# A change to a kernel

A Trainium2 kernel in raw Bass. Each change is traced through the code before it is run; then its result is given, and at the end why.

## The inputs

From the reference program:

~~~python
kernel_name = 'mk_adj_preln_d1_adj_r2_5d7581'
_drawn_inputs = setup_inputs
def setup_inputs(seed: int=0):
    np.random.seed(seed)
    _w = jnp.asarray
    def _rec_inputs():
        import jax
        import jax.numpy as jnp
        _gk = jax.random.key(seed)
        x = 7.22e-05 + 1 * jax.random.normal(jax.random.fold_in(_gk, 1), (64, 128, 512), jnp.float32)
        _a = jax.random.bernoulli(jax.random.fold_in(_gk, 2), 0.03125, (128, 128))
        _a = jnp.logical_or(_a, jnp.swapaxes(_a, -1, -2))
        _a = jnp.logical_or(_a, jnp.eye(128, dtype=bool))
        _af = _a.astype(jnp.float32)
        _af = _af * jax.random.uniform(jax.random.fold_in(_gk, 3), (128, 128), jnp.float32, 0.05, 0.108252)
        adj = _af
        return (x, adj)
    x, adj = _rec_inputs()
    def _L0_gnn_setup():
        import jax, jax.numpy as jnp
        import numpy as np
        def _ada_gcn(xn, weight, bias):
            N, B, L = xn.shape
            x_norm = xn / jnp.maximum(jnp.linalg.norm(xn, axis=-1, keepdims=True), 1e-12)
            mean_sim = jnp.einsum('nbl,mbl->nm', x_norm, x_norm) / B
            k = max(int(N * 0.3), 1)
            _, idx = jax.lax.top_k(mean_sim, k + 1)
            rows = jnp.arange(N)[:, None]
            non_self = idx != rows
            order = jnp.cumsum(non_self.astype(jnp.int32), axis=1) - 1
            keep = non_self & (order < k)
            mask = jnp.zeros((N, N), dtype=bool).at[jnp.broadcast_to(rows, idx.shape), idx].set(keep)
            A = jnp.where(mask, mean_sim, jnp.zeros((), mean_sim.dtype))
            deg = A.sum(axis=0)
            dinv = jnp.where(deg > 0, jax.lax.rsqrt(deg), jnp.zeros((), deg.dtype))
            An = dinv[:, None] * A * dinv[None, :]
            xw = jnp.einsum('nbl,lo->nbo', xn, weight)
            out = jnp.einsum('sd,sbl->dbl', An, xw) + bias
            return out
        key = jax.random.key(seed)
        k1, k2 = jax.random.split(key)
        B, L, N = (32, 128, 512)
        x = jax.random.normal(k1, (B, L, N), dtype=jnp.float32)
        limit = float(np.sqrt(6.0 / (L + L)))
        weight = jax.random.uniform(k2, (L, L), dtype=jnp.float32, minval=-limit, maxval=limit)
        bias = jnp.zeros((L,), dtype=jnp.float32)
        return {'x': x, 'weight': weight, 'bias': bias}
    _L0_gnn_all = _L0_gnn_setup()
    _L0_gnn_in = {k: v for k, v in _L0_gnn_all.items() if k in ('bias',)}
    del _L0_gnn_all
    return {'x': x, 'adj': adj, 'L0_gnn_bias': _L0_gnn_in['bias']}
def setup_inputs(seed=0):
    import zlib
    import numpy as np
    out = dict(_drawn_inputs(seed))
    spreads = {'L0_gnn_bias': (0.0, 0.1)}
    factors = {}
    for name, (base, spread) in spreads.items():
        noise = np.random.default_rng([zlib.crc32(name.encode()), seed]).standard_normal(out[name].shape)
        drawn = base * np.exp(spread * noise) if base else spread * noise
        out[name] = jnp.asarray(drawn.astype(out[name].dtype))
    for name, factor in factors.items():
        out[name] = (out[name] * factor).astype(out[name].dtype)
    return out
~~~

## The kernel

This version passes the check below. Parts that the changes do not touch are left out, as marked.

~~~python
import math
import concourse.bass as bass
from concourse import mybir
from contextlib import ExitStack
def normal_quantile(share):
    low, high = -8.0, 8.0
    for _ in range(60):
        z = (low + high) / 2
        if (1.0 + math.erf(z / math.sqrt(2.0))) / 2 < share:
            low = z
        else:
            high = z
    return (low + high) / 2
def adaptive_gcn_block(nc: bass.Bass, x: bass.AP, adj: bass.AP, bias: bass.AP, out: bass.AP):
    f32, f16, bf16, i32 = mybir.dt.float32, mybir.dt.float16, mybir.dt.bfloat16, mybir.dt.int32
    ALU = mybir.AluOpType
    ACT = mybir.ActivationFunctionType
    AX_X = mybir.AxisListType.X
    B, L, N = x.shape
    P = 128
    NC = N // P
    G = 2
    NS = 4
    NG = B // G
    LEAD = 3
    NQ = G * NC + G
    TOP = max(int(N * 0.3), 1)
    EPS = 1e-5
    XN_SCALE = 2.0 ** 14
    SIM_SCALE = 1.0 / (XN_SCALE * XN_SCALE * B)
    W_SCALE = 2.0 ** 13
    XW_SCALE = 2.0 ** 3
    NORM_SCALE = XW_SCALE / (XN_SCALE * W_SCALE)
    DINV_SCALE = 2.0 ** 6
    TOP_BIT = 29
    PICK = 16
    GOAL = TOP - PICK // 2
    QUANTILE = normal_quantile(1.0 - GOAL / (N - 1))
    DENSITY = N * math.exp(-QUANTILE * QUANTILE / 2) / math.sqrt(2 * math.pi)
    GAINS = (0.9, 0.8, 0.7)
    SEGS = 4
    EARLY = 20
    EARLY_FLAG, EARLY_KEPT, EARLY_DEG, EARLY_ROW = 15, 14, 17, 18
    MIX_BANKS = 4
    x_v = x.rearrange("(g j) l n -> g l j n", j=G)
    out_v = out.rearrange("(g j) l n -> g l j n", j=G)
    ctx = ExitStack()
    with ctx:
        def sb(name, shape, dt=f32):
            return ctx.enter_context(nc.sbuf_tensor(name, shape, dt))
        def pb(name):
            return ctx.enter_context(nc.psum_tensor(name, [P, N], f32))
        def sem(name):
            return ctx.enter_context(nc.semaphore(name))
        parts = sb("parts", [P, B, 2, N], f16)
        x_ring = sb("x_ring", [P, NS, G, N])
        h_ring = sb("h_ring", [P, NS, G, N])
        squares = sb("squares", [P, 4, N])
        squares_lo = sb("squares_lo", [P, 4, N], f16)
        wide = sb("wide", [P, 4, N])
        sim = sb("sim", [P, NC, N])
        an_hi = sb("an_hi", [P, NC, N], f16)
        an_lo = sb("an_lo", [P, NC, N], f16)
        ident = sb("ident", [P, P])
        ones = sb("ones", [P, 1])
        ones_hi = sb("ones_hi", [P, 1], bf16)
        ones_lo = sb("ones_lo", [P, 1], f16)
# ... lines 68 to 91 left out
        piece_largest = sb("piece_largest", [P, NC, SEGS, 8])
        piece_least = sb("piece_least", [P, NC])
        missed = sb("missed", [P, NC])
        largest = sb("largest", [P, NC, PICK])
        one_hot = sb("one_hot", [P, NC, PICK - 1])
        picked = sb("picked", [P, 2, NC, PICK - 1])
        value = sb("value", [P, 2, NC])
        unsure = sb("unsure", [P, NC + 1])
        unsure_rows = sb("unsure_rows", [1, 1], i32)
# ... lines 101 to 107 left out
        adjacency = h_ring[:, 0:2].rearrange("p s g n -> p (s g) n")
# ... lines 109 to 115 left out
        an_scale = sb("an_scale", [P, 1])
# ... lines 117 to 119 left out
        small = pb("small")
# ... lines 121 to 140 left out
        lo_ready = sem("lo_ready")
        dve_step = sem("dve_step")
        norm_scaled = sem("norm_scaled")
        gram_done = sem("gram_done")
        w_max_ready = sem("w_max_ready")
        w_row_ready = sem("w_row_ready")
        w_split_ready = sem("w_split_ready")
        act_evac = sem("act_evac")
        dve_evac = sem("dve_evac")
        turned = sem("turned")
        sim_full = sem("sim_full")
        sim_ready = sem("sim_ready")
        row_std_ready = sem("row_std_ready")
        unsure_ready = sem("unsure_ready")
        unsure_summed = sem("unsure_summed")
        redo_step = sem("redo_step")
        kept_first = sem("kept_first")
        kept_split = sem("kept_split")
        kept = sem("kept")
        row_means = sem("row_means")
        deg_summed = sem("deg_summed")
        deg_taken = sem("deg_taken")
        deg_root_ready = sem("deg_root_ready")
        dinv_ready = sem("dinv_ready")
        dinv_row_ready = sem("dinv_row_ready")
        an_wide = sem("an_wide")
        an_hi_ready = sem("an_hi_ready")
        an_ready = sem("an_ready")
        scale_ready = sem("scale_ready")
        xw_ready = sem("xw_ready")
        xw_wide = sem("xw_wide")
        xw_hi = sem("xw_hi")
        xw_lo = sem("xw_lo")
        x_again = [sem(f"x_again{i}") for i in range(NS)]
        mixed = sem("mixed")
        scaled = sem("scaled")
        added = sem("added")
        stored = [sem(f"stored{i}") for i in range(NS)]
        def upper_half(t, k):
            return t[:, k].bitcast(bf16).rearrange("p (n h) -> p n h", h=2)[:, :, 1]
        block = ctx.enter_context(nc.Block())
        @block.sync
        def _(sp):
            def load(g, slot):
                sp.dma_start(x_ring[:, slot], x_v[g]).then_inc(x_loaded[slot], 16)
            load(0, 0)
            sp.dma_start(w[:], adj).then_inc(s_w_in, 16)
            sp.dma_start(bias_t[:], bias.rearrange("(l a) -> l a", a=1)).then_inc(s_w_in, 16)
            for slot in range(1, NS):
                load(slot, slot)
            with sp.Fori(1, NG // NS) as p:
                for slot in range(NS):
                    g = p * NS + slot
                    sp.wait_ge(h_ready, (g - NS + 1) * G)
                    load(g, slot)
            def load_again(g, slot):
                sp.dma_start(x_ring[:, slot], x_v[g]).then_inc(x_again[slot], 16)
# ... lines 198 to 200 left out
            def store(g, slot):
                sp.wait_ge(added, (g + 1) * G)
                sp.dma_start(out_v[g], h_ring[:, slot]).then_inc(stored[slot], 16)
# ... lines 204 to 212 left out
        def _(pool):
# ... lines 214 to 217 left out
            nc.gpsimd.iota(order[:], pattern=[[1, PICK]], base=1, channel_multiplier=0,
                           allow_small_or_imprecise_dtypes=True)
            def first_half(q, i):
                if 0 <= i - 1 < NG:
# ... lines 222 to 233 left out
                if LEAD <= i - 1 < NG + LEAD:
                    pool.wait_ge(inv_ready, q)
                    nc.gpsimd.tensor_tensor(
                        node_norm[:, bass.ds((q - 1 - LEAD) * G, G), :].rearrange("p b c -> p (b c)"),
                        power[:, (i - 1) % 4, 0:G * NC], inv[:, (i - 1) % NS, 0:G * NC],
                        ALU.mult).then_inc(norm_kept, 1)
            for q in range(1, 5):
                first_half(q, q)
# ... lines 242 to 254 left out
            def xw_lo_part(b, k):
                pool.wait_ge(xw_hi, b + 1)
                nc.gpsimd.tensor_tensor(parts[:, b, 1, :], wide[:, k], parts[:, b, 0, :],
                                        ALU.subtract).then_inc(xw_lo, 1)
            def add_x(b, i):
                u, j = (i // G) % NS, i % G
                if j == 0:
                    pool.wait_ge(x_again[u], (b - u * G) * 2 + 16)
                pool.wait_ge(scaled, b + 1)
                y = h_ring[:, u, j, :]
                nc.gpsimd.tensor_tensor(y, y, x_ring[:, u, j, :], ALU.add).then_inc(added, 1)
            for b in range(EARLY):
                if b == EARLY_KEPT:
                    for i in range(2):
                        pool.wait_ge(kept_first, i + 1)
                        nc.gpsimd.tensor_tensor(adjacency_lo[:, i], adjacency[:, i], upper_half(adjacency, i),
                                                ALU.subtract).then_inc(kept_split, 1)
# ... lines 272 to 281 left out
        def _(act):
            act.wait_ge(s_memset, 1)
            def first_half(q, i):
                def relu(j):
                    b, u = (q - 1) * G + j, (i - 1) % NS
                    if j == 0:
                        act.wait_ge(ln_ready, q)
                    if i - 1 >= NS:
                        act.wait_ge(wide_ready, b + 1 - NS * G)
                    nc.scalar.activation(h_ring[:, u, j], x_ring[:, u, j], ACT.Relu, bias=shift[:, u, j:j + 1],
                                         scale=inv[:, u, G * NC + j:G * NC + j + 1]).then_inc(h_ready, 1)
                def square(j):
                    b, u = (q - 1) * G + j, (i - 1) % NS
                    act.wait_ge(h_ready, b + 1)
                    if i - 1 >= 2:
                        act.wait_ge(summed, b - 3)
                    nc.scalar.activation(squares[:, (u * G + j) % 4], h_ring[:, u, j],
                                         ACT.Square).then_inc(square_ready, 1)
                def hi_part(j):
                    b = (q - 4) * G + j
                    act.wait_ge(wide_ready, b + 1)
                    nc.scalar.activation(parts[:, b, 0, :], wide[:, ((i - 4) * G + j) % 4],
                                         ACT.Copy).then_inc(hi_ready, 1)
                new, old = 0 <= i - 1 < NG, 0 <= i - 4 < NG
                if new:
                    relu(0)
                if i < NG + LEAD:
                    act.wait_ge(power_ready, q + 1)
                    nc.scalar.activation(root[:, i % 2], power[:, i % 4], ACT.Sqrt).then_inc(root_ready, 1)
                if new:
# ... lines 312 to 316 left out
                    square(1)
                if old:
                    hi_part(1)
            for q in range(5):
                first_half(q, q)
            with act.Fori(5, 33, 4) as q:
                for i in range(5, 9):
                    first_half(q + (i - 5), i)
            for q in range(33, NG + 4):
                first_half(q, q)
            act.wait_ge(gram_done, 1)
            nc.scalar.activation(squares[:, 3], cross[:], ACT.Copy,
                                 scale=SIM_SCALE).then_inc(act_evac, 1)
            nc.scalar.activation(sim[:, 0, P:N], gram[0][:, P:N], ACT.Copy, scale=SIM_SCALE).then_inc(act_evac, 1)
            act.wait_ge(row_means, 1)
            nc.scalar.activation(row_std[:], row_mean[:, :, 1], ACT.Sqrt).then_inc(row_std_ready, 1)
            act.wait_ge(norm_scaled, 1)
            def early_scale(b):
                act.wait_ge(xw_ready, b + 1)
                if b >= 4:
                    act.wait_ge(xw_lo, b - 3)
                for c in range(NC):
                    last = nc.scalar.activation(wide[:, b % 4, c * P:(c + 1) * P], bank[b % 2][:, c * P:(c + 1) * P],
                                                ACT.Copy, scale=node_norm[:, b, c:c + 1])
                last.then_inc(xw_wide, 1)
            def xw_hi_part(b, k):
                act.wait_ge(xw_wide, b + 1)
                nc.scalar.activation(parts[:, b, 0, :], wide[:, k], ACT.Copy).then_inc(xw_hi, 1)
            early_scale(0)
            for b in range(1, EARLY):
                if b == EARLY_DEG:
                    act.wait_ge(deg_taken, 1)
                    nc.scalar.activation(deg_root[:], deg[:], ACT.Sqrt).then_inc(deg_root_ready, 1)
                early_scale(b)
                xw_hi_part(b - 1, (b - 1) % 4)
            xw_hi_part(EARLY - 1, (EARLY - 1) % 4)
            act.wait_ge(scale_ready, 1)
            for c in range(NC):
                act.wait_ge(an_wide, c + 1)
                nc.scalar.activation(an_hi[:, c], sim[:, c], ACT.Copy, scale=an_scale[:]).then_inc(an_hi_ready, 1)
            def scale_and_bias(b, i):
                u, j = (i // G) % NS, i % G
                if i >= NS * G and j == 0:
                    act.wait_ge(stored[u], (b - u * G) * 2)
                act.wait_ge(mixed, b + 1)
                nc.scalar.activation(h_ring[:, u, j], gram[i % MIX_BANKS][:], ACT.Identity,
                                     bias=bias_t[:], scale=out_scale[:]).then_inc(scaled, 1)
            def second_half(b, i):
                if i + EARLY < B:
                    xw_hi_part(b + EARLY, (i + EARLY) % 4)
                scale_and_bias(b, i)
            for b in range(8):
                second_half(b, b)
            with act.Fori(1, 5) as p:
                for i in range(8, 16):
                    second_half(p * 8 + (i - 8), i)
            for b in range(40, B):
                second_half(b, b)
        @block.vector
        def _(dve):
            def rsqrt_newton(v, approx_root, t, result, sems, count):
                def first():
                    nc.vector.reciprocal(t[:, 0], approx_root).then_inc(sems[0], 1)
                def second():
                    dve.wait_ge(sems[0], count)
                    nc.vector.scalar_tensor_tensor(out=t[:, 1], in0=v, scalar=-0.5, in1=t[:, 0],
                                                   op0=ALU.mult, op1=ALU.mult).then_inc(sems[1], 1)
                def third():
                    dve.wait_ge(sems[1], count)
                    nc.vector.tensor_tensor(t[:, 2], t[:, 1], t[:, 0], ALU.mult).then_inc(sems[2], 1)
                def fourth():
                    dve.wait_ge(sems[2], count)
                    return nc.vector.scalar_tensor_tensor(out=result, in0=t[:, 2], scalar=1.5, in1=t[:, 0],
                                                          op0=ALU.add, op1=ALU.mult)
                return first, second, third, fourth
            def bn_stats(q, i, j):
                if j == 0:
                    dve.wait_ge(x_loaded[i % NS], load_count(q, i))
                return nc.vector.bn_stats(stats[:, i % 2, j], x_ring[:, i % NS, j])
            def load_count(q, i):
                return (q - i % NS) * (16 // NS) + 16
            def first_half(q, i):
# ... lines 399 to 401 left out
                def unit_vectors(j):
                    b, u = (q - 4) * G + j, (i - 4) % NS
                    dve.wait_ge(bcast_ready, b + 1)
                    if i - 4 >= 2:
                        dve.wait_ge(lo_ready, b - 3)
                    nc.vector.scalar_tensor_tensor(out=wide[:, (u * G + j) % 4], in0=h_ring[:, u, j], scalar=XN_SCALE,
                                                   in1=bank[j][:], op0=ALU.mult, op1=ALU.mult).then_inc(wide_ready, 1)
                live = i < NG + LEAD
                if 0 <= i - 2 < NG:
# ... lines 411 to 450 left out
                if i < NG:
                    nc.vector.scalar_tensor_tensor(out=shift[:, i % NS], in0=mean_var[:, i % 4, :, 0], scalar=-1.0,
                                                   in1=inv[:, i % NS, var_cols], op0=ALU.mult,
                                                   op1=ALU.mult).then_inc(ln_ready, 1)
                if i + 1 < NG:
                    for j in range(G):
# ... lines 457 to 462 left out
            nc.vector.tensor_reduce(w_t[:, 0:1], w[:], axis=AX_X, op=ALU.max,
                                    apply_absolute_value=True).then_inc(w_max_ready, 1)
            dve.wait_ge(w_row_ready, 1)
            nc.vector.reduce_max(w_t[:, 1:2], bank[1][:, 0:P], AX_X).then_inc(dve_step, 1)
            dve.wait_ge(dve_step, 1)
            nc.vector.tensor_scalar_max(w_t[:, 2:3], w_t[:, 1:2], 2.0 ** -100).then_inc(dve_step, 1)
            dve.wait_ge(dve_step, 2)
            nc.vector.tensor_single_scalar(w_top[:].bitcast(i32), w_t[:, 2:3].bitcast(i32), 0x7F800000,
                                           ALU.bitwise_and).then_inc(dve_step, 1)
            dve.wait_ge(dve_step, 3)
            nc.vector.reciprocal(w_t[:, 3:4], w_top[:]).then_inc(dve_step, 1)
            dve.wait_ge(dve_step, 4)
            nc.vector.tensor_scalar(w[:], w[:], w_t[:, 3:4], W_SCALE, ALU.mult, ALU.mult).then_inc(dve_step, 1)
            dve.wait_ge(dve_step, 5)
            nc.vector.tensor_copy(w_hi[:], w[:]).then_inc(dve_step, 1)
            dve.wait_ge(dve_step, 6)
            nc.vector.tensor_tensor(w_lo[:], w[:], w_hi[:], ALU.subtract).then_inc(w_split_ready, 1)
            at = 6
# ... lines 481 to 492 left out
            for q in range(30, NG + 4):
                first_half(q, q)
            def step(ins):
                nonlocal at
                at += 1
                ins.then_inc(dve_step, 1)
                dve.wait_ge(dve_step, at)
            dve.wait_ge(gram_done, 1)
            for i in range(1, NC - 1):
# ... lines 502 to 517 left out
            nc.vector.tensor_copy(sim[:, 1, 0:P], bank[1][:, 0:P])
            nc.vector.tensor_copy(sim[:, 2, 0:2 * P], bank[1][:, P:3 * P]).then_inc(sim_full, 1)
            dve.wait_ge(sim_full, 1)
            sample = ((P, N), (2 * P, N), (0, 2 * P), (0, 3 * P))
            for i in range(NC):
                last = nc.vector.bn_stats(row_stats[:, i], sim[:, i, sample[i][0]:sample[i][1]])
            step(last)
            for i in range(NC):
                last = nc.vector.bn_aggr(row_mean[:, i], row_stats[:, i])
# ... lines 527 to 529 left out
            nc.vector.tensor_scalar_mul(per_count[:], row_std[:], 1.0 / DENSITY)
            step(nc.vector.scalar_tensor_tensor(out=theta[:], in0=row_std[:], scalar=QUANTILE, in1=row_mean[:, :, 0],
                                                op0=ALU.mult, op1=ALU.add))
            def count_reaching(to, thresholds):
                for i in range(NC):
                    last = nc.vector.tensor_scalar(an_hi[:, i], sim[:, i], thresholds[:, i:i + 1], None,
                                                   ALU.is_ge, ALU.add, accum_out=to[:, i:i + 1])
                return last
            for gain in GAINS:
                step(count_reaching(count, theta))
                step(nc.vector.scalar_tensor_tensor(out=move[:], in0=count[:], scalar=-float(GOAL), in1=per_count[:],
                                                    op0=ALU.add, op1=ALU.mult))
                step(nc.vector.scalar_tensor_tensor(out=theta[:], in0=move[:], scalar=gain, in1=theta[:],
                                                    op0=ALU.mult, op1=ALU.add))
            count_reaching(count, theta)
            for i in range(NC):
                last = nc.vector.scalar_tensor_tensor(out=under[:, i], in0=sim[:, i], scalar=theta[:, i:i + 1],
                                                      in1=sim[:, i], op0=ALU.is_lt, op1=ALU.mult)
            step(last)
            for i in range(NC):
                for k in range(SEGS):
                    last = nc.vector.max(piece_largest[:, i, k], under[:, i, k * (N // SEGS):(k + 1) * (N // SEGS)])
            step(last)
            pieces = piece_largest[:].rearrange("p c k e -> p c (k e)")
            nc.vector.tensor_reduce(piece_least[:], piece_largest[:, :, :, 7], axis=AX_X, op=ALU.max)
            for i in range(NC):
                last = nc.vector.max(largest[:, i, 0:8], pieces[:, i])
            step(last)
            for i in range(NC):
                last = nc.vector.match_replace(pieces[:, i], largest[:, i, 0:8], pieces[:, i], -2.0)
            step(last)
            nc.vector.tensor_scalar(rank_wanted[:], count[:], -1.0, float(TOP), ALU.mult, ALU.add)
            for i in range(NC):
                last = nc.vector.max(largest[:, i, 8:16], pieces[:, i])
            step(last)
            step(nc.vector.tensor_tensor(one_hot[:], order[:, 0:PICK - 1].unsqueeze(1).to_broadcast([P, NC, PICK - 1]),
                                         rank_wanted[:].unsqueeze(2).to_broadcast([P, NC, PICK - 1]), ALU.is_equal))
            nc.vector.tensor_tensor(picked[:, 0], one_hot[:], largest[:, :, 0:PICK - 1], ALU.mult)
            step(nc.vector.tensor_tensor(picked[:, 1], one_hot[:], largest[:, :, 1:PICK], ALU.mult))
            step(nc.vector.reduce_sum(value[:].rearrange("p a c -> p (a c)"),
                                      picked[:].rearrange("p a c k -> p (a c) k"), AX_X))
            step(nc.vector.tensor_tensor(missed[:], piece_least[:], value[:, 1], ALU.max))
            step(nc.vector.tensor_tensor(unsure[:, 0:NC], missed[:], value[:, 0], ALU.is_ge))
            nc.vector.reduce_max(unsure[:, NC:NC + 1], unsure[:, 0:NC], AX_X).then_inc(unsure_ready, 1)
            for i in range(NC):
                last = nc.vector.scalar_tensor_tensor(out=adjacency[:, i], in0=sim[:, i], scalar=value[:, 0, i:i + 1],
                                                      in1=sim[:, i], op0=ALU.is_ge,
                                                      op1=ALU.mult).then_inc(kept_first, 1)
            def split_kept(i):
                return nc.vector.tensor_tensor(adjacency_lo[:, i], adjacency[:, i], upper_half(adjacency, i),
                                               ALU.subtract)
            for i in (2, 3):
                dve.wait_ge(kept_first, i + 1)
                last = split_kept(i)
            step(last)
            dve.wait_ge(kept_split, 2)
            dve.wait_ge(unsure_summed, 1)
            step(nc.vector.tensor_copy(unsure_rows[:], small[0:1, 0:1]))
            redo = [0]
            def redo_wait(ins):
                redo[0] += 1
                ins.then_inc(redo_step, 1)
                dve.wait_ge(redo_step, redo[0])
            again = dve.value_load(unsure_rows[0:1, 0:1], min_val=0, max_val=P)
            with dve.If(again > 0):
                nc.vector.memset(best[:], 0)
                redo_wait(nc.vector.memset(bit[:], 1 << TOP_BIT))
                SEARCH = 5
                with dve.Fori(0, TOP_BIT + 1) as it:
                    start = it * SEARCH + redo[0]
                    nc.vector.tensor_tensor(cand[:], best[:], bit[:], ALU.bitwise_or).then_inc(redo_step, 1)
                    dve.wait_ge(redo_step, start + 1)
                    count_reaching(count, cand[:].bitcast(f32)).then_inc(redo_step, 1)
                    dve.wait_ge(redo_step, start + 2)
                    nc.vector.scalar_tensor_tensor(out=keep_bit[:], in0=count[:], scalar=float(TOP), in1=bit[:],
                                                   op0=ALU.is_ge, op1=ALU.mult).then_inc(redo_step, 1)
                    dve.wait_ge(redo_step, start + 3)
                    nc.vector.tensor_tensor(best[:], best[:], keep_bit[:], ALU.bitwise_or).then_inc(redo_step, 1)
                    nc.vector.tensor_single_scalar(bit[:], bit[:], 1, ALU.logical_shift_right).then_inc(redo_step, 1)
                    dve.wait_ge(redo_step, start + 5)
                redo[0] += (TOP_BIT + 1) * SEARCH
                for i in range(NC):
                    best_f = best[:, i:i + 1].bitcast(f32)
                    nc.vector.tensor_scalar(above[:, 0], sim[:, i], best_f, None, ALU.is_gt, ALU.add,
                                            accum_out=count[:, i:i + 1])
                    redo_wait(nc.vector.tensor_scalar(equal[:, 0], sim[:, i], best_f, None, ALU.is_equal))
                    nc.vector.tensor_scalar(need[:, i:i + 1], count[:, i:i + 1], -1.0, float(TOP), ALU.mult, ALU.add)
                    redo_wait(nc.vector.tensor_tensor_scan(rank[:, 0], equal[:, 0], zeros[:], 0.0, ALU.add, ALU.add))
                    redo_wait(nc.vector.scalar_tensor_tensor(out=equal[:, 0], in0=rank[:, 0], scalar=need[:, i:i + 1],
                                                             in1=equal[:, 0], op0=ALU.is_le, op1=ALU.mult))
                    redo_wait(nc.vector.tensor_tensor(above[:, 0], above[:, 0], equal[:, 0], ALU.add))
                    redo_wait(nc.vector.tensor_tensor(adjacency[:, i], sim[:, i], above[:, 0], ALU.mult))
                    redo_wait(split_kept(i))
            nc.vector.engine_nop().then_inc(kept, 1)
            dve.wait_ge(deg_summed, 1)
            nc.vector.tensor_scalar_max(deg[:], small[:, 0:NC], 2.0 ** -100).then_inc(deg_taken, 1)
            dve.wait_ge(deg_root_ready, 1)
            newton = rsqrt_newton(deg[:], deg_root[:], deg_t, deg_t[:, 3], (newton_a, newton_b, newton_c), NG + LEAD + 1)
            for part in newton[:3]:
                part()
            step(newton[3]())
            nc.vector.scalar_tensor_tensor(out=dinv[:], in0=deg[:], scalar=2.0 ** -100, in1=deg_t[:, 3],
                                           op0=ALU.is_gt, op1=ALU.mult).then_inc(dinv_ready, 1)
            dve.wait_ge(dinv_row_ready, 1)
            step(nc.vector.reduce_max(d_top[:, 0:1], small[:], AX_X))
            def an(i):
                nc.vector.scalar_tensor_tensor(out=sim[:, i], in0=adjacency[:, i], scalar=dinv[:, i:i + 1],
                                               in1=small[:], op0=ALU.mult, op1=ALU.mult).then_inc(an_wide, 1)
            an(0)
            step(nc.vector.tensor_scalar_max(d_top[:, 1:2], d_top[:, 0:1], 2.0 ** -5))
            step(nc.vector.tensor_single_scalar(d_top[:, 2:3].bitcast(i32), d_top[:, 1:2].bitcast(i32), 0x7F800000,
                                                ALU.bitwise_and))
            step(nc.vector.reciprocal(d_top[:, 3:4], d_top[:, 2:3]))
            nc.vector.tensor_scalar(an_scale[:], d_top[:, 3:4], d_top[:, 3:4], DINV_SCALE * DINV_SCALE,
                                    ALU.mult, ALU.mult).then_inc(scale_ready, 1)
            an(1)
            step(nc.vector.tensor_scalar(out_scale[:], d_top[:, 2:3], d_top[:, 2:3], w_top[:], ALU.mult, ALU.mult))
            step(nc.vector.tensor_scalar_mul(out_scale[:], out_scale[:], 1.0 / (XW_SCALE * DINV_SCALE * DINV_SCALE)))
            for i in range(NC):
                if i + 2 < NC:
                    an(i + 2)
                dve.wait_ge(an_hi_ready, i + 1)
                nc.vector.scalar_tensor_tensor(out=an_lo[:, i], in0=sim[:, i], scalar=an_scale[:], in1=an_hi[:, i],
                                               op0=ALU.mult, op1=ALU.subtract).then_inc(an_ready, 1)
            def scale_by_norm(b, i):
                dve.wait_ge(xw_ready, b + 1)
                dve.wait_ge(xw_lo, b - 3)
                nc.vector.tensor_tensor(
                    wide[:, i % 4].rearrange("p (c l) -> p c l", c=NC), bank[i % 2][:].rearrange("p (c l) -> p c l", c=NC),
                    node_norm[:, b, :].unsqueeze(2).to_broadcast([P, NC, P]), ALU.mult).then_inc(xw_wide, 1)
            with dve.Fori(EARLY // 4, B // 4) as p:
                for i in range(4):
                    scale_by_norm(p * 4 + i, i)
        @block.tensor
        def _(pe):
            pe.wait_ge(s_memset, 1)
            for t in gram + [cross]:
                nc.tensor.matmul(t[:], zeros[:, 0:P], zeros[:], start=True, stop=False, skip_group_check=True)
            pe.wait_ge(s_const, 2)
            pe.wait_ge(w_max_ready, 1)
            nc.tensor.matmul(bank[1][:, 0:P], w_t[:, 0:1].to_broadcast([P, P]), ident[:], is_transpose=True,
                             start=True, stop=True).then_inc(w_row_ready, 1)
            def first_half(q, i):
                def broadcast(j):
                    b, r = (q - 4) * G + j, (i - 1) % NS
                    if j == 0:
                        pe.wait_ge(inv_ready, q)
                    if i - 4 >= 1:
                        pe.wait_ge(wide_ready, b - 1)
                    elif j == 1:
                        pe.wait_ge(w_split_ready, 1)
                    for c in range(NC):
                        k = j * NC + c
# ... lines 683 to 685 left out
                def sum_squares(j):
                    b, k = (q - 2) * G + j, ((i - 2) * G + j) % 4
                    if j == 0 and i - 2 >= 1:
                        pe.wait_ge(power_ready, q - 2 + LEAD)
                    pe.wait_ge(square_split[j], q - 1)
                    upper = upper_half(squares, k)
                    for c in range(NC):
                        at = small[:, j * NC + c:j * NC + c + 1]
                        nodes = slice(c * P, (c + 1) * P)
                        nc.tensor.matmul(at, upper[:, nodes], ones_hi[:], start=True, stop=False)
                        last = nc.tensor.matmul(at, squares_lo[:, k, nodes], ones_lo[:], start=False, stop=True)
                    last.then_inc(summed, 1)
                for j in range(G):
# ... lines 699 to 705 left out
            def gram_step(b, final):
                pe.wait_ge(lo_ready, b + 1)
                for i in range(NC):
                    own = slice(i * P, (i + 1) * P)
                    hi_i, lo_i = parts[:, b, 0, own], parts[:, b, 1, own]
                    nc.tensor.matmul(gram[i][:, i * P:N], hi_i, parts[:, b, 0, i * P:N],
                                     start=False, stop=final and i == NC - 1, skip_group_check=True)
                    last = nc.tensor.matmul(cross[:, own], hi_i, lo_i, start=False, stop=final, skip_group_check=True)
                    if i < NC - 1:
                        right = slice((i + 1) * P, N)
                        nc.tensor.matmul(gram[i][:, right], hi_i, parts[:, b, 1, right],
                                         start=False, stop=False, skip_group_check=True)
                        nc.tensor.matmul(gram[i][:, right], lo_i, parts[:, b, 0, right],
                                         start=False, stop=final, skip_group_check=True)
                if final:
                    last.then_inc(gram_done, 1)
            for q in range(2, 5):
                first_half(q, q)
            with pe.Fori(5, 33, 4) as q:
                for i in range(5, 9):
                    first_half(q + (i - 5), i)
            for q in range(33, NG + 5):
                first_half(q, q)
            pe.wait_ge(act_evac, 1)
            for i in range(NC):
                last = nc.tensor.transpose(small[:, i * P:(i + 1) * P], diag_half[:, i], ident[:])
            last.then_inc(turned, 1)
            pe.wait_ge(act_evac, 2)
            pe.wait_ge(dve_evac, 1)
            for k, (i, j) in enumerate(((0, 3), (1, 3), (2, 3))):
                nc.tensor.transpose(bank[0][:, k * P:(k + 1) * P], sim[:, i, j * P:(j + 1) * P], ident[:])
            for k, (i, j) in enumerate(((0, 1), (0, 2), (1, 2))):
                last = nc.tensor.transpose(bank[1][:, k * P:(k + 1) * P], sim[:, i, j * P:(j + 1) * P], ident[:])
            last.then_inc(turned, 1)
            pe.wait_ge(w_split_ready, 1)
            pe.wait_ge(sim_full, 1)
            def project(b, i):
                if i >= 2:
                    pe.wait_ge(xw_wide, b - 1)
                for c in range(NC):
                    to = bank[i % 2][:, c * P:(c + 1) * P]
                    nodes = slice(c * P, (c + 1) * P)
                    nc.tensor.matmul(to, parts[:, b, 0, nodes], w_hi[:], start=True, stop=False)
                    nc.tensor.matmul(to, parts[:, b, 0, nodes], w_lo[:], start=False, stop=False)
                    last = nc.tensor.matmul(to, parts[:, b, 1, nodes], w_hi[:], start=False, stop=True)
                last.then_inc(xw_ready, 1)
            for b in range(EARLY_FLAG):
                project(b, b)
            pe.wait_ge(unsure_ready, 1)
            nc.tensor.matmul(small[0:1, 0:1], unsure[:, NC:NC + 1], ones[:], start=True,
                             stop=True).then_inc(unsure_summed, 1)
            for b in range(EARLY_FLAG, EARLY_DEG):
                project(b, b)
            pe.wait_ge(kept, 1)
            for d in range(NC):
                for c in range(NC):
                    nodes = slice(d * P, (d + 1) * P)
                    nc.tensor.matmul(small[:, d:d + 1], upper_half(adjacency, c)[:, nodes], ones_hi[:],
                                     start=c == 0, stop=False)
                    last = nc.tensor.matmul(small[:, d:d + 1], adjacency_lo[:, c, nodes], ones_lo[:],
                                            start=False, stop=c == NC - 1)
            last.then_inc(deg_summed, 1)
            for b in range(EARLY_DEG, EARLY_ROW):
                project(b, b)
            pe.wait_ge(dinv_ready, 1)
            for c in range(NC):
                last = nc.tensor.matmul(small[:, c * P:(c + 1) * P], dinv[:, c:c + 1].to_broadcast([P, P]), ident[:],
                                        is_transpose=True, start=True, stop=True)
            last.then_inc(dinv_row_ready, 1)
            for b in range(EARLY_ROW, EARLY):
                project(b, b)
            def mix(b, i):
                to = gram[i % MIX_BANKS]
                if i >= MIX_BANKS:
                    pe.wait_ge(scaled, b + 1 - MIX_BANKS)
                pe.wait_ge(xw_lo, b + 1)
                for c in range(NC):
                    if i == 0:
                        pe.wait_ge(an_ready, c + 1)
                    cols = slice(c * P, (c + 1) * P)
                    nc.tensor.matmul(to[:], parts[:, b, 0, cols], an_hi[:, c], start=c == 0, stop=False)
                    nc.tensor.matmul(to[:], parts[:, b, 0, cols], an_lo[:, c], start=False, stop=False)
                    last = nc.tensor.matmul(to[:], parts[:, b, 1, cols], an_hi[:, c], start=False, stop=c == NC - 1)
                last.then_inc(mixed, 1)
            def second_half(b, i):
                if i + EARLY < B:
                    project(b + EARLY, i + EARLY)
                mix(b, i)
            for b in range(4):
                second_half(b, b)
            with pe.Fori(1, (B - EARLY) // 4) as p:
                for i in range(4, 8):
                    second_half(p * 4 + (i - 4), i)
            with pe.Fori((B - EARLY) // 4, B // 4) as p:
                for i in range(B - EARLY, B - EARLY + 4):
                    mix(p * 4 + (i - (B - EARLY)), i)
_INS = ['x', 'adj', 'L0_gnn_bias']
_OUTS = [((64, 128, 512), 'float32')]
def kernel(**inputs):
    import numpy as _np
    import concourse.bacc as _bacc
    from concourse import mybir as _mybir
    from concourse.bass_utils import run_bass_kernel_spmd as _run
    nc = _bacc.Bacc("TRN2", target_bir_lowering=False, num_devices=1)
    arrays, args = {}, []
    for name in _INS:
        a = _np.ascontiguousarray(inputs[name])
        arrays[f"in_{name}_dram"] = a
        args.append(nc.dram_tensor(f"in_{name}_dram", a.shape, _mybir.dt.from_np(a.dtype), kind="ExternalInput").ap())
    for i, (shape, dtype) in enumerate(_OUTS):
        dt = _mybir.dt.from_np(_np.dtype(dtype))
        args.append(nc.dram_tensor(f"out_{i}_dram", shape, dt, kind="ExternalOutput").ap())
# ... lines 818 to 821 left out
~~~

## The check

Each version is built for the chip and then run in the instruction-level simulator with its race detector on. The run must end, and the outputs must be finite and agree with the reference within bounds. A version can fail by a data race, a semaphore race, a deadlock, NaN or inf, wrong values, a read of memory that it has not written, or a refusal by the build. The simulator fills memory that was never written with NaN and refuses most reads of bytes that still belong to an earlier tile.

## Change 1, to the kernel above

~~~diff
--- before.py
+++ after.py
@@ -40,7 +40,8 @@
     GAINS = (0.9, 0.8, 0.7)
     SEGS = 4
     EARLY = 20
-    EARLY_FLAG, EARLY_KEPT, EARLY_DEG, EARLY_ROW = 15, 14, 17, 18
+    EARLY_FLAG, EARLY_KEPT, EARLY_DEG, EARLY_ROW = 15, 14, 17, 17
+    EARLY_AN = 18
     MIX_BANKS = 4
     x_v = x.rearrange("(g j) l n -> g l j n", j=G)
     out_v = out.rearrange("(g j) l n -> g l j n", j=G)
@@ -347,13 +348,15 @@
                 if b == EARLY_DEG:
                     act.wait_ge(deg_taken, 1)
                     nc.scalar.activation(deg_root[:], deg[:], ACT.Sqrt).then_inc(deg_root_ready, 1)
+                if b == EARLY_AN:
+                    act.wait_ge(scale_ready, 1)
+                    for c in range(NC):
+                        act.wait_ge(an_wide, c + 1)
+                        nc.scalar.activation(an_hi[:, c], sim[:, c], ACT.Copy,
+                                             scale=an_scale[:]).then_inc(an_hi_ready, 1)
                 early_scale(b)
                 xw_hi_part(b - 1, (b - 1) % 4)
             xw_hi_part(EARLY - 1, (EARLY - 1) % 4)
-            act.wait_ge(scale_ready, 1)
-            for c in range(NC):
-                act.wait_ge(an_wide, c + 1)
-                nc.scalar.activation(an_hi[:, c], sim[:, c], ACT.Copy, scale=an_scale[:]).then_inc(an_hi_ready, 1)
             def scale_and_bias(b, i):
                 u, j = (i // G) % NS, i % G
                 if i >= NS * G and j == 0:
@@ -568,29 +571,37 @@
             step(nc.vector.tensor_tensor(picked[:, 1], one_hot[:], largest[:, :, 1:PICK], ALU.mult))
             step(nc.vector.reduce_sum(value[:].rearrange("p a c -> p (a c)"),
                                       picked[:].rearrange("p a c k -> p (a c) k"), AX_X))
-            step(nc.vector.tensor_tensor(missed[:], piece_least[:], value[:, 1], ALU.max))
-            step(nc.vector.tensor_tensor(unsure[:, 0:NC], missed[:], value[:, 0], ALU.is_ge))
+            def keep(i):
+                nc.vector.scalar_tensor_tensor(out=adjacency[:, i], in0=sim[:, i], scalar=value[:, 0, i:i + 1],
+                                               in1=sim[:, i], op0=ALU.is_ge, op1=ALU.mult).then_inc(kept_first, 1)
+            nc.vector.tensor_tensor(missed[:], piece_least[:], value[:, 1], ALU.max).then_inc(dve_step, 1)
+            keep(0)
+            dve.wait_ge(dve_step, at + 1)
+            nc.vector.tensor_tensor(unsure[:, 0:NC], missed[:], value[:, 0], ALU.is_ge).then_inc(dve_step, 1)
+            keep(1)
+            dve.wait_ge(dve_step, at + 2)
             nc.vector.reduce_max(unsure[:, NC:NC + 1], unsure[:, 0:NC], AX_X).then_inc(unsure_ready, 1)
-            for i in range(NC):
-                last = nc.vector.scalar_tensor_tensor(out=adjacency[:, i], in0=sim[:, i], scalar=value[:, 0, i:i + 1],
-                                                      in1=sim[:, i], op0=ALU.is_ge,
-                                                      op1=ALU.mult).then_inc(kept_first, 1)
+            at += 2
+            for i in range(2, NC):
+                keep(i)
             def split_kept(i):
                 return nc.vector.tensor_tensor(adjacency_lo[:, i], adjacency[:, i], upper_half(adjacency, i),
                                                ALU.subtract)
+            dve.wait_ge(unsure_summed, 1)
+            step(nc.vector.tensor_copy(unsure_rows[:], small[0:1, 0:1]))
             for i in (2, 3):
                 dve.wait_ge(kept_first, i + 1)
                 last = split_kept(i)
-            step(last)
+            last.then_inc(dve_step, 1)
+            at += 1
+            again = dve.value_load(unsure_rows[0:1, 0:1], min_val=0, max_val=P)
+            dve.wait_ge(dve_step, at)
             dve.wait_ge(kept_split, 2)
-            dve.wait_ge(unsure_summed, 1)
-            step(nc.vector.tensor_copy(unsure_rows[:], small[0:1, 0:1]))
             redo = [0]
             def redo_wait(ins):
                 redo[0] += 1
                 ins.then_inc(redo_step, 1)
                 dve.wait_ge(redo_step, redo[0])
-            again = dve.value_load(unsure_rows[0:1, 0:1], min_val=0, max_val=P)
             with dve.If(again > 0):
                 nc.vector.memset(best[:], 0)
                 redo_wait(nc.vector.memset(bit[:], 1 << TOP_BIT))
@@ -788,9 +799,9 @@
                     last = nc.tensor.matmul(to[:], parts[:, b, 1, cols], an_hi[:, c], start=False, stop=c == NC - 1)
                 last.then_inc(mixed, 1)
             def second_half(b, i):
+                mix(b, i)
                 if i + EARLY < B:
                     project(b + EARLY, i + EARLY)
-                mix(b, i)
             for b in range(4):
                 second_half(b, b)
             with pe.Fori(1, (B - EARLY) // 4) as p:
~~~

### Trace

1. The hunks, in order.
   - Constants: EARLY_ROW goes 18 to 17, and EARLY_AN = 18 is new.
   - ACT: the `scale_ready` / `an_wide` / `an_hi` block moves from after the early loop to b == 18, before `early_scale(18)`. It touches an_hi, sim, an_scale and an_hi_ready.
   - DVE: `keep(0)` and `keep(1)` are interleaved with the missed/unsure ops. The `unsure_rows` copy and `value_load` move ahead of the kept_split wait. This touches adjacency, unsure, small, dve_step and kept_first.
   - PE: `second_half` issues `mix(b, i)` before `project(b + EARLY, ...)`. It touches the gram banks, bank[0..1], xw_ready and mixed.

2. EARLY_ROW = 17. PE runs project 0..16, waits `kept`, and sums the degrees. `range(17, 17)` is empty, so it then waits `dinv_ready`. Does that need project(17)? DVE's dinv needs `deg_root_ready`, which ACT gives at b == 17 before `early_scale(17)`. ACT gets there after `early_scale(16)` (xw_ready 17, from project(16)) and `xw_hi_part(15)`. There is no cycle. The transposes into small follow `dinv_ready`, which DVE issues after `deg_taken`, so small's degree columns have already been read.

3. ACT block at b == 18, checked for a hang. ACT has issued `early_scale(17)`, which needs xw_ready 18 from project(17), issued after the row transposes that need only dinv_ready. It then waits `scale_ready`. DVE reaches that after `dinv_row_ready`, an(0) and the d_top steps. For c = 0 and 1, an_wide 1 and 2 come from an(0) and an(1). For c = 2, an(2) is issued before DVE waits `an_hi_ready` 1. For c = 3, an(3) is issued before the wait for 2. The exchange closes.

4. Bytes of an_hi. Its earlier writer is `count_reaching` on DVE, used as a scratch output, also inside the If. The instructions that follow wait through dve_step or redo_step, and `scale_ready` comes much later. ACT's write therefore follows, and PE reads only after an_ready. This closes.

5. DVE bookkeeping. Let at = A after the reduce_sum step. The missed op makes dve_step A+1, and `dve.wait_ge(dve_step, at + 1)` follows keep(0). The unsure op makes A+2 and is waited with `at + 2` before reduce_max; then `at += 2`. keep reads value, which the reduce_sum step covers. kept_first still counts 1..4 in the order i = 0..3, so Pool's waits for 1 and 2 and DVE's for 3 and 4 mean the same slices.

6. The moved flag read. `unsure_summed` comes from PE after project(14), which needs xw_wide 13. That needs `early_scale(12)` and xw_lo 9. Pool's stop at b == 14 waits kept_first 1 and 2, already issued by DVE. No hang arises. The copy of `small[0:1, 0:1]` is stepped, so `value_load` sees it. split_kept(3) increments dve_step, and `dve.wait_ge(dve_step, at)` plus `dve.wait_ge(kept_split, 2)` stand before the If, so the redo writes to adjacency are ordered after Pool's reads.

7. PE reorder, first trip: mix(0) waits an_ready 1..4 and xw_lo 1, then project(20) waits `xw_wide` >= 19. Does mix(0) need project(20)? It does not. For b = 4, mix(4) waits scaled 1. ACT gives that after `xw_hi_part(20)`, which needs scale_by_norm(20) and project(20), issued after mix(0). In a middle trip, b = 30, mix waits scaled 27 = scale_and_bias(26), preceded by xw_hi_part(46), and project(46) follows mix(26). At the last, b = 43, project(63) is issued and mix alone follows. No cycle shows on the printed lines; Pool's main second loop is left out.

8. The waits removed with ACT's old block. xw_wide has two producers: ACT's `early_scale` for b = 0..19 and DVE's `scale_by_norm` for b >= 20. Previously `an_hi` was issued after `xw_hi_part(19)`, whose `act.wait_ge(xw_wide, b + 1)` demands 20. DVE's loop on `an_hi_ready` up to 4 therefore placed scale_by_norm(20) after early_scale(19). Now an_hi_ready reaches 4 before early_scale(18) is issued. Does anything else hold DVE's increment back?

9. Waits of scale_by_norm(20): `xw_ready` >= 21 and `xw_lo` >= 17.
   - xw_ready 21 comes from project(20), which waits xw_wide >= 19. That is ACT's early_scale(18), not 19.
   - mix(0) ahead of it needs only an_ready and xw_lo 1, both independent of early_scale(19).
   - xw_lo 17 is Pool's part 16, which waits xw_hi 17 from `xw_hi_part(16)`, issued at b == 17.
   
   early_scale(19) itself waits only xw_ready 20 and xw_lo 16. So ACT's increment for b = 19 and DVE's for b = 20 are unordered, and either may take xw_wide from 19 to 20.

10. Who waits for 20: `xw_hi_part(19)` on ACT and project(21) on PE (`xw_wide` >= b - 1 = 20). If DVE's increment arrives first, project(21) may write bank[1] while early_scale(19) still reads bank[1]. xw_hi_part(19) may also read wide[3] before early_scale(19) has completed; both are on ACT, but issue order is not completion. The Trainium skill's PSUM page says a TensorE write against a ScalarE read on one bank and quadrant is an error, so the lost order has a real victim. On likely timing, mix(0)'s twelve 512-column matmuls give early_scale(19) time to finish, so the bank clash itself may not occur in a run. The semaphore ambiguity holds whatever the timing.

11. Other touched memory. scale_and_bias(0) overwrites h_ring slot 0, which is adjacency, after mixed 1, hence after an_ready 4 and the an reads. The gram banks were evacuated before sim_full 1, waited by PE. These close.

12. Weighing: no hang, no wrong index, no illegal operand. The one fault is xw_wide, whose value 20 can be met by ACT's b = 19 or DVE's b = 20 once an_hi_ready no longer follows xw_hi_part(19). A race detector that follows ordering should report it at the increments or at the waits for 20. The bank[1] clash is the dependent consequence and ranks second. The forecast is a semaphore race.

Verdict before the run: it fails with a semaphore race (chance of passing: 10 in 100).

### Result

The version failed with a semaphore race.

~~~text
SemaphoreRace: DVE (I-2226) increments semaphore 155:xw_wide from 20 to 21 and is not ordered after Activation (I-1222)'s wait for it >= 20, which can be met by Activation (I-1218) (incremented it to 20) and also by this update: on hardware the wait may pass after either.
~~~

## Trying a fix

Steps 8 to 10 found it. The message's wait for at least 20 is `xw_hi_part(19)`, counting through `early_scale(19)`; the DVE's 20 to 21 increment is `scale_by_norm(20)`. The DVE must follow all `EARLY` increments, which also protects `project(21)` and bank[1].

~~~diff
--- before.py
+++ after.py
@@ -669,4 +669,5 @@
                     wide[:, i % 4].rearrange("p (c l) -> p c l", c=NC), bank[i % 2][:].rearrange("p (c l) -> p c l", c=NC),
                     node_norm[:, b, :].unsqueeze(2).to_broadcast([P, NC, P]), ALU.mult).then_inc(xw_wide, 1)
+            dve.wait_ge(xw_wide, EARLY)
             with dve.Fori(EARLY // 4, B // 4) as p:
                 for i in range(4):
~~~

Every DVE increment of `xw_wide` now follows the twenty ACT increments, so waits for 19 or 20 cannot count it early. No cycle arises: the `an_hi_ready` exchange is finished, and `early_scale(19)` needs only `project(19)` and `xw_lo` 16. The early ACT block and PE reorder remain. The remaining risk is another race behind the first, perhaps involving the left-out Pool loop. Chance of passing: 89 in 100.

The patched version passed the check.

The run confirms that one DVE wait for `EARLY` clears the check; it was not run on a chip. It cures the fault and gives up overlap of `scale_by_norm(20)` with `early_scale(19)`. Raising the wait of `project(20)` to 20 is another place. That `xw_lo` 16 arrives rests partly on left-out Pool lines.

## Why change 1 failed

The settled rule for a wait for at least a count is that an uncounted increment is safe when ordered after the wait, or after the increments that the wait counted. Before the change, `an_hi_ready` carried the first order from ACT to DVE; the added DVE wait supplies the second. Had DVE's increment come first on a chip, the collision on bank[1] could have given wrong data; that order was not run.

The trace in hindsight. The forecast of the change was right. Steps 8 and 9 decided it. The failing run shows that ACT's wait for 20 was ambiguous; it does not show the bank[1] clash, which step 12 rightly ranked second.

Step 10 counts short in "mix(0)'s twelve 512-column matmuls give early_scale(19) time to finish": `project(21)` also follows mix(1), so twenty-four such matmuls stand before it. The timing remark is a guess that no run tests. Step 8's "an_hi_ready reaches 4 before early_scale(18) is issued" is strictly an order of issue: ACT issues those four increments first, but nothing makes it wait for all four to land. Step 7 left Pool's second loop open; the patched version ended its run, so no deadlock appeared there.

To carry over. When a block that signals another engine moves earlier past a wait on a semaphore both engines increment, check whether the second engine's first increment is still ordered, for every wait that counts the first engine's increments, after that wait or after the increments which it counts.
